# A change to a kernel

A Trainium2 kernel in raw Bass. Each change is traced through the code before it is run; then its result is given, and at the end why.

## The inputs

From the reference program:

~~~python
kernel_name = 'mk_decoder_postln_d1_seqx_r2_0cd444'
~~~

The reference program's inputs, by name, type and shape:

~~~text
x: float32 [8, 512, 512]
ctx_1024: float32 [8, 512, 512]
L0_attn_W: float32 [512, 1536]
L0_xattn_Wq: float32 [512, 1024]
L0_xattn_bq: float32 [1024]
L0_xattn_Wk: float32 [512, 1024]
L0_xattn_bk: float32 [1024]
L0_xattn_Wv: float32 [512, 1024]
L0_xattn_bv: float32 [1024]
L0_xattn_Wo: float32 [1024, 512]
L0_xattn_bo: float32 [512]
L0_ffn_cond: float32 [4, 2048, 256]
L0_ffn_mask: float32 [4, 2048]
L0_ffn_W_shared: float32 [512, 512]
L0_ffn_W_expert: float32 [512, 512]
L0_ffn_W_gate: float32 [512, 7]
L0_ffn_bias: float32 [512]
~~~

## The kernel

This version passes the check below. Parts that the changes do not touch are left out, as marked.

~~~python
import math
from contextlib import ExitStack
import concourse.bass as bass
from concourse import mybir
F32 = mybir.dt.float32
F32R = mybir.dt.float32r
ALU = mybir.AluOpType
ACT = mybir.ActivationFunctionType
AX = mybir.AxisListType
P = 128
HI, LO = 0, 1
EPS = 1e-5
NEG = 9000000000000000.0
TERMS = ((HI, HI), (HI, LO), (LO, HI))
# ... lines 15 to 18 left out
        step = 512 if 4 * math.prod(shape[1:]) >= 512 else 32
# ... lines 20 to 26 left out
def three_pass(nc, out, stationary, moving, depth):
    last = (depth - 1, TERMS[-1])
    for k in range(depth):
        for s, m in TERMS:
            ins = nc.tensor.matmul(out, stationary(s, k), moving(m, k), start=(k == 0 and s == m == HI),
                                   stop=((k, (s, m)) == last))
    return ins
class Norm:
    def __init__(self, sc, T, D, name="norm", credit=0):
        self.T, self.D, self.credit = T, D, credit
# ... lines 37 to 39 left out
        self.summed, self.have_stat, self.step, self.have_var, self.have_std, self.normed, self.passed = (
            sc.sem(f"{name}_{n}") for n in ("summed", "have_stat", "step", "have_var", "have_std", "normed", "passed"))
# ... lines 42 to 45 left out
    VARIANCE_STEPS, STEPS = 6, 11
# ... lines 47 to 49 left out
    def variance(self, nc, b):
# ... lines 51 to 53 left out
        self.link(nc, n, v.tensor_scalar(self.mean[:, :], self.mean[:, :], 0.5, None, ALU.mult))
        self.link(nc, n, v.tensor_tensor(self.t[:, :], st[:, :, 1], st[:, :, 4], ALU.subtract))
        self.link(nc, n, v.tensor_tensor(self.t[:, :], self.t[:, :], self.t[:, :], ALU.mult))
        self.link(nc, n, v.tensor_tensor(self.u[:, :], st[:, :, 2], st[:, :, 5], ALU.add))
        self.link(nc, n, v.tensor_scalar(self.u[:, :], self.u[:, :], 1.0 / self.D, EPS, ALU.mult, ALU.add))
        v.scalar_tensor_tensor(out=self.var[:, :], in0=self.t[:, :], scalar=0.25, in1=self.u[:, :], op0=ALU.mult,
# ... lines 60 to 63 left out
    def inverse(self, nc, b):
# ... lines 65 to 67 left out
        self.link(nc, n, v.tensor_tensor(self.t[:, :], self.r[:, :], self.r[:, :], ALU.mult))
        self.link(nc, n, v.tensor_tensor(self.t[:, :], self.t[:, :], self.var[:, :], ALU.mult))
        self.link(nc, n, v.tensor_scalar(self.t[:, :], self.t[:, :], -0.5, 1.5, ALU.mult, ALU.add))
        self.link(nc, n, v.tensor_tensor(self.r[:, :], self.r[:, :], self.t[:, :], ALU.mult))
    def scale_on_pool(self, nc, b, y):
        nc.gpsimd.wait_ge(self.step, self.STEPS * b + self.STEPS)
        nc.gpsimd.sem_inc(self.passed, 1)
        for i in range(self.T):
            nc.gpsimd.tensor_scalar(y[:, i, :], y[:, i, :], self.mean[:, i:i + 1], self.r[:, i:i + 1], ALU.subtract,
                                    ALU.mult).then_inc(self.normed, 1)
    def scale(self, nc, out, y):
        v = nc.vector
        for i in range(self.T):
            v.tensor_scalar(out[:, i, :], y[:, i, :], self.mean[:, i:i + 1], self.r[:, i:i + 1], ALU.subtract,
                            ALU.mult).then_inc(self.normed, 1)
class Part:
    pass
def wait(eng, sem, n):
    if n > 0:
        eng.wait_ge(sem, n)
class Held:
    def __init__(self, sc, T, D, H, DK, NB):
        self.first, self.second, self.third = (sc.sb(f"{n}_buffer", [P, 2, 4, 512], F32R)
                                               for n in ("first", "second", "third"))
# ... lines 92 to 104 left out
    x2, T = held.x2[:, u, :, :], held.norm2.T
# ... lines 106 to 108 left out
def load_ctx(nc, held, cparts, b):
    for k, loaded in enumerate(held.c_loaded):
        n = 2 * held.first.shape[-1]
        nc.sync.dma_start(as_f32(held.first[:, :, k, :]),
# ... lines 113 to 118 left out
def self_attention(nc, sc, held, banks, x, xT, ctxT, wqT, wkT, wv, wpair, biases, ident, x1, xparts, cparts, wparts,
                   NB, S, D, QSCALE):
    T, K = S // P, D // P
    NWP = len(wparts)
    assert T == 4 and K == 4 and K == NWP and D == S
    sp, pool, act, dve, pe = nc.sync, nc.gpsimd, nc.scalar, nc.vector, nc.tensor
    proj, spsum, tpsum, opsum = banks
    A, WV, qp = held.first, held.second, held.third
# ... lines 127 to 134 left out
    wsp, wraw = sc.sb("wsp", [P, NWP, 2, D], F32R), sc.sb("wraw", [P, NWP, D])
    csp, craw = sc.sb("csp", [P, K, 2, S], F32R), sc.sb("craw", [P, K, S])
# ... lines 137 to 139 left out
    norm = Norm(sc, T, D)
# ... lines 141 to 151 left out
         "passed"))
    (w_loaded, w_scaled, w_hi, w_lo, w_stored, craw_loaded, c_hi, c_lo, c_stored) = (sc.sem(n) for n in (
        "w_loaded", "w_scaled", "w_hi", "w_lo", "w_stored", "craw_loaded", "c_hi", "c_lo", "c_stored"))
    me = Part()
    me.wparts, me.norm, me.x1t_out, me.v_lo, me.lower, me.pt_lo = wparts, norm, x1t_out, v_lo, lower, pt_lo
    me.w_stored, me.c_stored, me.y_stored, me.c_lo, me.cut, me.s_mm = w_stored, c_stored, y_stored, c_lo, cut, s_mm
    def load_xT(b):
        sp.dma_start(xraw[:, :, :], xT[b].rearrange("(k p) n -> p k n", p=P)).then_inc(xT_loaded, 16)
    def load_w(b):
        sp.dma_start(wraw[:, :, :], wpair[b].rearrange("w p n -> p w n")).then_inc(w_loaded, 16)
    def load_c(b):
        sp.dma_start(craw[:, :, :], ctxT[b].rearrange("(k p) n -> p k n", p=P)).then_inc(craw_loaded, 16)
    def store_w(b, w):
        sp.wait_ge(w_lo, NWP * b + w + 1)
        sp.dma_start(wparts[w][b], as_f32(wsp[:, w, :, :])).then_inc(w_stored, 16)
# ... lines 167 to 172 stand in the diff
    def sync_begin():
        for k in range(T):
            for w, src in enumerate((wqT, wkT)):
                sp.dma_start(wide[w][:, k, :], src[k * P:(k + 1) * P, :]).then_inc(loaded[w][k], 16)
        load_xT(0)
        sp.dma_start(wide[2][:, :, :], wv.rearrange("(k p) n -> p k n", p=P)).then_inc(wv_loaded, 16)
        for raw, src in zip(held.raw_b, biases):
            sp.dma_start(raw[:, :], src).then_inc(held.b_loaded, 16)
        load_w(0)
        load_c(0)
    def sync_loads(b):
        if b < NB - 1:
            sp.wait_ge(x_lo, K * b + K)
            load_xT(b + 1)
        if b:
            sp.wait_ge(y_stored, 16 * b)
            sp.wait_ge(x1t_mm, K * b)
        sp.dma_start(y[:, :, :], x[b].rearrange("(t p) d -> p t d", p=P)).then_inc(x_loaded, 16)
# ... lines 191 to 202 stand in the diff
        load_ctx(nc, held, cparts, 0)
        sp.wait_ge(s_mm, T * NB)
        sp.wait_ge(w_stored, 16 * NWP * NB)
        load_half(nc, held.third, wparts[2], 0, held.wv_loaded)
        sp.wait_ge(x_lo, K * NB)
    def sync_next_x1T():
        sp.wait_ge(v_mm, T * NB)
        sp.wait_ge(x1t_stored, 16 * (NB - 1))
        sp.dma_start(as_f32(held.second[:, :, :, :]), xparts[0]).then_inc(held.x_loaded, 16)
    def sync_end():
        sp.wait_ge(y_stored, 16 * NB)
        sp.wait_ge(x1t_stored, 16 * (NB - 1 + K))
    def sync_last_x1T():
        b, dst = NB - 1, xparts[NB - 1].rearrange("p (a k n) -> p a k n", a=2, k=K)
        for k in range(K):
            sp.wait_ge(x1t_out, K * b + k + 1)
            sp.dma_start(dst[:, :, k, :], as_f32(x1t[:, :, k, :])).then_inc(x1t_stored, 16)
    me.sync_begin, me.sync_loads, me.store_y = sync_begin, sync_loads, store_y
    me.sync_next_stage, me.sync_next_x1T, me.sync_last_x1T, me.sync_end = (
        sync_next_stage, sync_next_x1T, sync_last_x1T, sync_end)
    def gpsimd_begin():
        pool.memset(strip[:, :(T - 1) * P], 0.0).then_inc(strip_step, 1)
        pool.memset(strip[:, (T - 1) * P:], 1.0).then_inc(strip_step, 1)
        pool.wait_ge(strip_step, 2)
# ... lines 227 to 249 stand in the diff
    def gpsimd_batch(b):
        for i in range(T):
            pool.wait_ge(have_rden, T * b + i + 1)
            pool.sem_inc(passed, 1)
# ... lines 254 to 262 stand in the diff
        wait(act, s_mm, T * b)
        wait(act, v_mm, T * b)
        for k in range(K):
            act.copy(xp[:, HI, k, :], xraw[:, k, :]).then_inc(x_hi, 1)
    def q_hi_tile(b, m):
        act.wait_ge(q_mm, K * b + m + 1)
        act.copy(qp[:, HI, m, :], proj[:, m % 2, :]).then_inc(q_hi, 1)
    def x1_hi_tile(b, k):
# ... lines 271 to 276 stand in the diff
        for k in range(T):
            for w in range(2):
                act.wait_ge(loaded[w][k], 16)
                act.copy(part[w][:, HI, k, :], wide[w][:, k, :]).then_inc(fold_hi, 1)
        split_x_hi(0)
        for m in range(T):
            act.wait_ge(a_mm, m + 1)
            act.activation(A[:, HI, m, :], fold[m], ACT.Copy, scale=float(D) ** -0.5).then_inc(a_hi, 1)
        q_hi_tile(0, 0)
        act.wait_ge(wv_loaded, 16)
        for k in range(T):
# ... lines 288 to 297 stand in the diff
            wait(act, lower, (T - 1) * b)
            act.activation(prob[:, i, :], ms[:, i, :], ACT.Exp, bias=negmax[:, i:i + 1], scale=-1.0,
                           accum_out=den[:, i:i + 1]).then_inc(prob_exp, 1)
        def v_tile(i):
            act.wait_ge(v_mm, T * b + i + 1)
            wait(act, av_mm, T * b)
            act.copy(vp[:, HI, i, :], proj[:, i % 2, :]).then_inc(v_hi, 1)
        for i in range(T - 1):
            v_tile(i)
        for k in range(T):
            n = (k + 1) * P
            act.wait_ge(t_mm, T * b + k + 1)
            act.copy(pt[:, HI, k, :n], turned_bank(k)[:, :n]).then_inc(pt_hi, 1)
        v_tile(T - 1)
        if b < NB - 1:
            split_x_hi(b + 1)
            q_hi_tile(b + 1, 0)
            norm.root(nc, b)
# ... lines 316 to 320 left out
    me.scalar_begin, me.scalar_batch, me.x1_hi_tile = scalar_begin, scalar_batch, x1_hi_tile
    def split_x_lo(b, ks):
        for k in ks:
            dve.wait_ge(x_hi, K * b + k + 1)
            dve.tensor_tensor(xp[:, LO, k, :], xraw[:, k, :], as_f32(xp[:, HI, k, :]), ALU.subtract).then_inc(x_lo, 1)
    def q_lo_tile(b, m):
        dve.wait_ge(q_hi, K * b + m + 1)
        dve.tensor_tensor(qp[:, LO, m, :], proj[:, m % 2, :], as_f32(qp[:, HI, m, :]), ALU.subtract).then_inc(q_lo, 1)
    def x1_lo_tile(b, k):
# ... lines 330 to 332 left out
    def vector_begin():
# ... lines 334 to 339 left out
        for m in range(T):
            dve.wait_ge(a_hi, m + 1)
            dve.scalar_tensor_tensor(out=A[:, LO, m, :], in0=fold[m], scalar=float(D) ** -0.5,
                                     in1=as_f32(A[:, HI, m, :]), op0=ALU.mult, op1=ALU.subtract).then_inc(a_lo, 1)
# ... lines 344 to 347 left out
        q_lo_tile(0, 0)
# ... lines 349 to 352 left out
        for m in range(1, K):
            q_lo_tile(0, m)
        dve.wait_ge(held.b_loaded, 48)
        for raw, dst, scale in zip(held.raw_b, (held.bks, held.bqs, held.bvs), (1.0, QSCALE, 1.0)):
            halves = dst[:, :].rearrange("p (h b j) -> p h b j", h=2, b=NB)
            for b in range(NB):
                dve.tensor_scalar(halves[:, :, b, :], raw[:, :].rearrange("p (h j) -> p h j", h=2), scale, None,
                                  ALU.mult).then_inc(held.bias_ready, 1)
    def cut_tile(b, i):
        dve.wait_ge(s_mm, T * b + i + 1)
        wait(dve, masked, T * b - T + i + 1)
        wait(dve, prob_exp, T * b - T + i + 1)
        dve.tensor_tensor(upper[:, i, i * P:], spsum[:, i % 2, i * P:], strip[:, (T - 1) * P:(2 * T - 1 - i) * P],
                          ALU.mult).then_inc(cut, 1)
    def left_part(b, j):
# ... lines 368 to 372 left out
        dve.scalar_tensor_tensor(out=y[:, i, :], in0=spsum[:, 0, :], scalar=prob[:, i, 0:1], in1=y[:, i, :],
                                 op0=ALU.mult, op1=ALU.add).then_inc(lower, 1)
    def recip(b, i):
        dve.wait_ge(prob_exp, T * b + i + 1)
        dve.reciprocal(rden[:, i:i + 1], den[:, i:i + 1]).then_inc(have_rden, 1)
    def sum_tile(b, i):
# ... lines 379 to 381 left out
        dve.tensor_tensor(y[:, i, :], opsum[:, i % 2, :], y[:, i, :], ALU.add).then_inc(norm.summed, 1)
    def vector_batch(b):
        for i in range(T):
# ... lines 385 to 387 left out
            dve.tensor_scalar(gone[:, i, i * P:], upper[:, i, i * P:], 0.0, -NEG, ALU.is_equal,
                              ALU.mult).then_inc(is_zero, 1)
            if b and i == 0:
                x1_lo_tile(b - 1, 2)
                x1_lo_tile(b - 1, 3)
# ... lines 393 to 395 left out
            else:
                recip(b, i - 1)
# ... lines 398 to 401 left out
            if 0 < i < T - 1:
                recip(b, i - 1)
        recip(b, T - 1)
# ... lines 405 to 420 left out
        more = b < NB - 1
        if more:
            split_x_lo(b + 1, (0,))
        sum_tile(b, 0)
        if more:
            split_x_lo(b + 1, (1,))
        norm.stats(nc, b, 0, y)
        sum_tile(b, 1)
        if more:
            split_x_lo(b + 1, (2, 3))
        sum_tile(b, 2)
        sum_tile(b, 3)
        for i in range(1, T):
            norm.stats(nc, b, i, y)
        norm.variance(nc, b)
# ... lines 436 to 452 stand in the diff
        else:
            wait(pe, v_lo, T * b - 2 + m + 1)
        def tokens(h, k):
            if m == 0 and h == HI:
                pe.wait_ge(x_lo, K * b + k + 1)
                if b == 0:
                    pe.wait_ge(a_lo, k + 1)
            return xp[:, h, k, :]
        three_pass(nc, proj[:, m % 2, :], lambda h, k: A[:, h, k, m * P:(m + 1) * P], tokens, K).then_inc(q_mm, 1)
    def x1_turn(b, k):
        pe.wait_ge(norm.normed, T * b + T)
        if k < 2:
            pe.wait_ge(pt_lo, T * b + T)
        else:
            pe.wait_ge(x1t_out, K * b + k - 1)
# ... lines 468 to 481 left out
    def score_tile(b, i):
        if i >= 2:
            pe.wait_ge(cut, T * b + i - 1)
        elif i == 0:
            wait(pe, lower, (T - 1) * b)
        else:
            wait(pe, cut, T * b)
# ... lines 489 to 500 left out
    def turn(b, k):
        if k < 2:
            wait(pe, x1t_out, K * b)
        else:
            wait(pe, norm.summed, T * b)
        pe.wait_ge(prob_ready, T * b + k + 1)
        for i in range(k + 1):
            t = pe.transpose(turned_bank(k)[:, i * P:(i + 1) * P], prob[:, i, k * P:(k + 1) * P], ident[:, :])
        t.then_inc(t_mm, 1)
# ... lines 510 to 520 left out
    def av_tile(b, i):
        if i >= 2:
            pe.wait_ge(norm.summed, T * b + i - 1)
# ... lines 524 to 532 left out
    def tensor_batch(b):
# ... lines 534 to 544 left out
        for k in range(T):
            turn(b, k)
# ... lines 547 to 555 left out
    me.tensor_begin, me.tensor_batch, me.x1_turn = tensor_begin, tensor_batch, x1_turn
    return me
def cross_attention(nc, sc, held, banks, before, y_steps, xparts, cparts, wqparts, wkparts, wvparts, woparts, bo, WsT,
                    ident, NB, S, D, H, DK):
    T, K = S // P, D // P
    HALVES, HH = 2, H // 2
# ... lines 562 to 564 left out
    TILES, STEPS, LEAD = T * HH, T * HH // 2, 4
# ... lines 566 to 569 left out
    MADE = [name for name in SLOTS if name[0] != "O"]
# ... lines 571 to 586 left out
    def ahead(g, step, last):
        h, t = divmod(2 * step + LEAD, TILES)
        return [] if h and last else [(g + h, t), (g + h, t + 1)]
    def slot(step, first, last):
        name = SLOTS[step]
        return None if (first and name[0] == "O") or (last and name[-1] == "+") else name
    def head_before(g, step, first):
        return [(g, 2 * step // T - 1)] if step else [] if first else [(g - 1, HH - 1)]
    sp, pool, act, dve, pe = nc.sync, nc.gpsimd, nc.scalar, nc.vector, nc.tensor
    WV, cp, xp = held.third, held.first, held.second
# ... lines 597 to 602 left out
    ks = sc.sb("ks", [P, 2, 2, 2, S], F32R)
# ... lines 604 to 621 left out
    me = Part()
# ... lines 623 to 635 left out
    def double_k(g, name):
        ring = int(name[1]) % 2
        for e in range(2):
            own, other = sides(e)
            sp.wait_ge(proj_lo, split(g, name, e))
            sp.dma_start(as_f32(ks[other, ring, e, :, :]),
                         as_f32(ks[own, ring, e, :, :])).then_inc(k_doubled[e], 16)
# ... lines 643 to 645 left out
    def sync_first():
# ... lines 647 to 650 left out
        before.store_y(NB - 1)
# ... lines 652 to 654 left out
        before.sync_last_x1T()
# ... lines 656 to 662 left out
        before.sync_end()
    def sync_group(g, b, h, opens, closes):
        last = closes and h == HALVES - 1
        nb, nh = (0, h + 1) if closes else (b + 1, h)
        if closes:
            sp.wait_ge(proj_mm, made(g, "V3"))
            if last:
# ... lines 670 to 674 left out
        for name, following in (("K2", (h, 3)), ("K3", (nh, 0))):
            final = last and following[1] == 0
# ... lines 677 to 679 left out
            if name == "K3" and not last:
# ... lines 681 to 685 left out
            if name == "K3" and not last:
                load_x(nb)
        if not last:
# ... lines 689 to 694 left out
        if opens:
            wait(sp, wo_mm, T * g)
            load_half(nc, WO, woparts, h, wo_loaded)
        if not last:
# ... lines 699 to 718 left out
    me.sync_weights, me.sync_all = sync_weights, sync_all
    def norm_tile(g, t):
        n, i = divmod(t, T)
        pool.wait_ge(have_rden, TILES * g + t + 1)
        pool.sem_inc(passed, 1)
        nc.gpsimd.tensor_scalar(prob[:, n % 2, i, :], prob[:, n % 2, i, :], rden[:, n % 2, i:i + 1], 1.0,
                                ALU.mult, ALU.mult).then_inc(p_ready, 1)
    def split_hi(g, j):
        pool.wait_ge(o_sum, HH * g + 2 * j + 2)
        if j == 0:
            wait(pool, wo_mm, T * g)
        pool.sem_inc(passed, 1)
        nc.gpsimd.tensor_scalar(op[:, HI, j, :], osum[:, j % 2, :], 1.0, 1.0, ALU.mult,
                                ALU.mult).then_inc(op_hi, 1)
    def split_lo(g, j):
        pool.wait_ge(op_hi, PAIRS * g + j + 1)
        nc.gpsimd.tensor_tensor(op[:, LO, j, :], osum[:, j % 2, :], as_f32(op[:, HI, j, :]),
                                ALU.subtract).then_inc(op_lo, 1)
    SPLIT_AT = {9: 0, 10: 1, 13: 2}
    def pool_group(g, u, first, last):
        for step in range(STEPS):
            for tile in ahead(g, step, last):
                norm_tile(*tile)
            if step == 0 and not first:
                split_hi(g - 1, PAIRS - 1)
                split_lo(g - 1, PAIRS - 1)
            if step in SPLIT_AT:
                split_hi(g, SPLIT_AT[step])
                split_lo(g, SPLIT_AT[step])
            if last and 2 * step + LEAD == TILES:
                pool.wait_ge(held.bo_loaded, 16)
                add_bo(nc, held, 0, 0)
    def gpsimd_all():
# ... lines 752 to 755 left out
        split_lo(GROUPS - 1, PAIRS - 1)
    me.gpsimd_all = gpsimd_all
    def exp_tile(g, t):
        n, i = divmod(t, T)
        head = HH * g + n
        act.wait_ge(smax, T * head + i + 1)
        if i == 0:
            wait(act, t_mm, T * head - T)
        nc.scalar.activation(prob[:, n % 2, i, :], spsum[:, i % 2, :], ACT.Exp,
                             bias=negmax[:, n % 2, i:i + 1], scale=1.0,
                             accum_out=den[:, n % 2, i:i + 1]).then_inc(p_exp, 1)
    def proj_hi_part(g, name, u):
        bank, j = projp[:, SLOTS.index(name) % 2, :], int(name[1])
        G = g + 1 if name[-1] == "+" else g
        act.wait_ge(proj_mm, made(g, name))
        if name[0] == "V":
            if j == 0:
                wait(act, av_mm, TILES * (G - 1))
            ring = 1 - u if name[-1] == "+" else u
            nc.scalar.copy(vs[:, ring, j, :, 0:DK],
                           bank.rearrange("p (h d) -> p h d", d=DK)).then_inc(proj_hi, 1)
            return
        bias = bks if name[0] == "K" else bqs
        wait(act, s_mm, T * (HH * G + 2 * j - 2))
        for e in range(2):
            rows = sides(e)[0]
            dst = ks[rows, j % 2, e, HI, :] if name[0] == "K" else qs[rows, j % 2, e, :]
            nc.scalar.activation(dst, bank[rows, :], ACT.Identity,
                                 bias=bias[rows, bass.ds(G * PAIRS + j, 1)], scale=1.0).then_inc(proj_hi, 1)
    def pt_hi_tile(g, t):
        act.wait_ge(t_mm, TILES * g + t + 1)
        wait(act, av_mm, TILES * g + t - 1)
        nc.scalar.copy(pt[:, t % 2, HI, :], tpsum[:, t % 2, :]).then_inc(pt_hi, 1)
    def o_first(g, n):
        head = HH * g + n
        act.wait_ge(av_mm, T * head + T)
        wait(act, o_sum, head - 1)
        nc.scalar.activation(opart[sides(n % 2)[0], :], opsum[0:DK, n % 2, :], ACT.Identity,
# ... lines 794 to 808 stand in the diff
                act.wait_ge(held.ws_loaded, 16)
                act.wait_ge(proj_mm, made(g, "Q3"))
                nc.scalar.copy(held.second[:, HI, k, :], held.x2[:, 1, k, :]).then_inc(held.ws_hi, 1)
    def scalar_all():
        act.wait_ge(bias_ready, 3 * NB)
        act.wait_ge(before.lower, (T - 1) * NB)
        proj_hi_part(-1, "V0+", 1)
        before.norm.root(nc, NB - 1)
        act.wait_ge(before.w_stored, 16 * len(before.wparts) * NB)
        proj_hi_part(-1, "K0+", 1)
        proj_hi_part(-1, "Q0+", 1)
        proj_hi_part(-1, "V1+", 1)
        before.x1_hi_tile(NB - 1, 0)
        before.x1_hi_tile(NB - 1, 1)
        proj_hi_part(-1, "V2+", 1)
        before.x1_hi_tile(NB - 1, 2)
        before.x1_hi_tile(NB - 1, 3)
        act.wait_ge(before.c_stored, 16 * NB)
        exp_tile(0, 0)
        exp_tile(0, 1)
        proj_hi_part(-1, "K1+", 1)
        exp_tile(0, 2)
        exp_tile(0, 3)
        proj_hi_part(-1, "Q1+", 1)
        act.wait_ge(before.y_stored, 16 * NB)
# ... lines 834 to 836 left out
    me.scalar_all = scalar_all
    def max_tile(g, t):
        n, i = divmod(t, T)
        dve.wait_ge(s_mm, TILES * g + t + 1)
        nc.vector.tensor_reduce(negmax[:, n % 2, i:i + 1], spsum[:, i % 2, :], AX.X, ALU.max,
                                negate=True).then_inc(smax, 1)
    def recip(g, t):
        n, i = divmod(t, T)
        dve.wait_ge(p_exp, TILES * g + t + 1)
        nc.vector.reciprocal(rden[:, n % 2, i:i + 1], den[:, n % 2, i:i + 1]).then_inc(have_rden, 1)
    def proj_lo_part(g, name, u, heads=(0, 1)):
# ... lines 848 to 856 left out
        for e in heads:
            rows, other = sides(e)
            dve.wait_ge(proj_hi, split(g, name, e))
            if name[0] == "K":
                hi, lo = ks[rows, j % 2, e, HI, :], ks[rows, j % 2, e, LO, :]
# ... lines 862 to 873 left out
    def pt_lo_tile(g, t):
        dve.wait_ge(pt_hi, TILES * g + t + 1)
        nc.vector.tensor_tensor(pt[:, t % 2, LO, :], tpsum[:, t % 2, :], as_f32(pt[:, t % 2, HI, :]),
                                ALU.subtract).then_inc(pt_lo, 1)
    def o_second(g, n):
        head = HH * g + n
        dve.wait_ge(o_part, head + 1)
        wait(dve, op_lo, PAIRS * g + n // 2 - 1)
        rows = sides(n % 2)[0]
        nc.vector.tensor_tensor(osum[rows, n // 2 % 2, :], opsum[DK:P, n % 2, :], opart[rows, :],
                                ALU.add).then_inc(o_sum, 1)
    def finish_slot(g, u, step, first, last):
        name = slot(step, first, last)
        if name and name[0] == "O":
            add_out(g, name)
        elif name:
# ... lines 890 to 902 stand in the diff
                    o_second(*head)
            if last and step in WS_AT:
                k = WS_AT.index(step)
# ... lines 906 to 917 stand in the diff
        before.x1_lo_tile(NB - 1, 1)
        proj_lo_part(-1, "V2+", 1)
        before.x1_lo_tile(NB - 1, 2)
        before.x1_lo_tile(NB - 1, 3)
        max_tile(0, 0)
        max_tile(0, 1)
        proj_lo_part(-1, "K1+", 1)
        max_tile(0, 2)
        recip(0, 0)
        max_tile(0, 3)
        recip(0, 1)
        recip(0, 2)
        recip(0, 3)
        groups(vector_group)
        o_second(GROUPS - 1, HH - 1)
# ... lines 933 to 939 left out
        norm2.scale(nc, x2, x2)
        add_out(GROUPS, "O2")
        add_out(GROUPS, "O3")
    me.vector_all = vector_all
    def bank_free(g, name, first, before=True):
        s = SLOTS.index(name) - 2
        while first and s >= 0 and SLOTS[s][0] == "O":
# ... lines 947 to 949 left out
        if SLOTS[s][0] == "O":
# ... lines 951 to 953 left out
    def project(g, name, u):
# ... lines 955 to 967 left out
        for n, (k, s, m) in enumerate(mms):
# ... lines 969 to 972 left out
            elif name[0] == "Q":
                l, r = wq[:, s, k, :], xp[:, m, k, :]
            elif name[0] == "V":
# ... lines 976 to 981 left out
        ins.then_inc(wo_mm if name[0] == "O" else proj_mm, 1)
    def scores(g, t):
        n, i = divmod(t, T)
        head, j, e = HH * g + n, n // 2, n % 2
        if i == 0:
            pe.wait_ge(proj_lo, split(*pair_slot(g, "Q", j), e))
            pe.wait_ge(k_doubled[e], 16 * (PAIRS * g + j + 1))
        wait(pe, p_exp, T * head + i - 1)
        for m in (HI, LO):
            ins = nc.tensor.matmul(spsum[:, i % 2, :], qs[:, j % 2, e, i * P:(i + 1) * P],
                                   ks[:, j % 2, e, m, :], start=(m == HI), stop=(m == LO))
        ins.then_inc(s_mm, 1)
    def turn(g, t):
        n, k = divmod(t, T)
        head = HH * g + n
        wait(pe, pt_lo, T * head + k - 1)
        for i in range(T):
            if k == 0:
                pe.wait_ge(p_ready, T * head + i + 1)
            ins = nc.tensor.transpose(tpsum[:, k % 2, i * P:(i + 1) * P],
                                      prob[:, n % 2, i, k * P:(k + 1) * P], ident[:, :])
        ins.then_inc(t_mm, 1)
    def values(g, t, u):
        n, k = divmod(t, T)
        head = HH * g + n
        if k == 0:
            wait(pe, o_sum, head - 1)
        if n == 0:
            pe.wait_ge(proj_lo, split(g, "V3") if k == T - 1 else split(g - 1, f"V{k}+"))
        pe.wait_ge(pt_lo, T * head + k + 1)
        for m in (HI, LO):
# ... lines 1013 to 1033 stand in the diff
        project(-1, "K0+", 1)
        bank_free(-1, "Q0+", False)
        project(-1, "Q0+", 1)
        bank_free(-1, "V1+", False)
        project(-1, "V1+", 1)
        before.x1_turn(NB - 1, 0)
        before.x1_turn(NB - 1, 1)
        bank_free(-1, "V2+", False)
        project(-1, "V2+", 1)
        before.x1_turn(NB - 1, 2)
        before.x1_turn(NB - 1, 3)
        pe.wait_ge(before.lower, (T - 1) * NB)
        scores(0, 0)
        scores(0, 1)
        bank_free(-1, "K1+", False)
        project(-1, "K1+", 1)
        scores(0, 2)
        scores(0, 3)
        bank_free(-1, "Q1+", False)
        project(-1, "Q1+", 1)
        pe.wait_ge(before.x1t_out, K * NB)
        pe.wait_ge(before.norm.summed, T * NB)
        groups(tensor_group)
        values(GROUPS - 1, TILES - 2, 1)
        values(GROUPS - 1, TILES - 1, 1)
        for i in range(T):
            if i >= 2:
                pe.wait_ge(wo_out, T * (GROUPS - 1) + i - 1)
            project(GROUPS, f"O{i}", 0)
    me.tensor_all = tensor_all
    return me
def feed_forward(nc, y_in, WeT, Wg, bias, held, ident, out, NB, S, D, NG):
    T, K, RING = S // P, D // P, 2
# ... lines 1067 to 1069 left out
    with ExitStack() as ctx:
# ... lines 1071 to 1085 left out
        (we_loaded, g_zero, g_loaded, w_hi, w_lo, b_loaded, xb_made, t_mm, x2_hi, x2_lo, gate_mm, gate_out, lt_mm,
         g_max, e_done, e_pad, w_step, w_done, prod_mm, z_mid) = (sc.sem(n) for n in (
             "we_loaded", "g_zero", "g_loaded", "w_hi", "w_lo", "b_loaded", "xb_made", "t_mm", "x2_hi", "x2_lo", "gate_mm",
# ... lines 1089 to 1099 left out
        with nc.Block() as block:
            @block.sync
            def _(sp):
# ... lines 1103 to 1108 left out
                def step(b, u, c, more):
                    if more == RING:
# ... lines 1111 to 1113 left out
                    if more:
                        sp.wait_ge(norm3.normed, done(T * b + T))
                        sp.dma_start(out[b].rearrange("(t p) d -> p t d", p=P), z[:, u, :, :]).then_inc(z_stored[u], 16)
                    else:
                        for i in range(T):
                            sp.wait_ge(norm3.normed, done(T * b + i + 1))
# ... lines 1120 to 1124 left out
            def _(pool):
# ... lines 1126 to 1128 left out
                def add_bias(b, u, c):
                    pool.wait_ge(norm2.normed, T * b + T)
# ... lines 1131 to 1137 left out
                def step(b, u, c, more):
                    if more:
                        add_bias(b + 1, (u + 1) % RING, c + (u + 1) // RING)
                    if more == RING:
                        add_bo(nc, held, u, c + 1)
                    if more:
# ... lines 1144 to 1146 left out
            def _(act):
                act.sem_inc(e_done, CREDIT)
                act.sem_inc(gate_out, CREDIT)
                def turn_hi(b, u):
                    for k in range(K):
                        act.wait_ge(t_mm, K * b + k + 1)
                        act.wait_ge(prod_mm, done(T * b - T))
                        nc.scalar.copy(x2T[:, u, HI, k, :], turned[:, k % 2, :]).then_inc(x2_hi, 1)
                def gate_copy(b):
                    act.wait_ge(gate_mm, b + 1)
                    act.wait_ge(lt_mm, done(b))
                    nc.scalar.copy(logitT[:, :], gateT[:, :]).then_inc(gate_out, 1)
                turn_hi(0, 0)
                act.wait_ge(g_loaded, 16)
                nc.scalar.copy(G[:, HI, :, :], graw[:, :, :]).then_inc(w_hi, 1)
                act.wait_ge(we_loaded, 16)
                for k in range(K):
                    nc.scalar.copy(W[EXPERT][:, HI, k, :], raw[:, k, :]).then_inc(w_hi, 1)
                gate_copy(0)
                def step(b, u, c, more):
                    act.wait_ge(g_max, b + 1)
                    act.wait_ge(w_done, done(b))
                    for i in range(T):
                        nc.scalar.activation(e[:, i, :NG], logit[:, i, :NG], ACT.Exp, bias=gneg[:, i:i + 1], scale=1.0,
                                             accum_out=den[:, i:i + 1]).then_inc(e_done, 1)
                    if more:
                        norm2.root(nc, b + 1)
                        turn_hi(b + 1, (u + 1) % RING)
                        gate_copy(b + 1)
                    norm3.root(nc, b)
                batches(act, step)
            @block.vector
            def _(dve):
                for s in (x2_lo, w_done, norm3.summed, norm3.normed):
                    dve.sem_inc(s, CREDIT)
# ... lines 1182 to 1189 stand in the diff
                def gate_max(b):
                    dve.wait_ge(lt_mm, done(b + 1))
                    v.tensor_reduce(gneg[:, :], logit[:, :, :NG], AX.X, ALU.max, negate=True).then_inc(g_max, 1)
                def route_weights(b):
                    count = [WEIGHT_STEPS * b]
                    def link(ins):
                        count[0] = count[0] + 1
                        ins.then_inc(w_step, 1)
                        dve.wait_ge(w_step, count[0])
                    dve.wait_ge(e_done, done(T * b + T))
                    link(v.reciprocal(den[:, :], den[:, :]))
                    for i in range(T):
                        link(v.tensor_scalar(e[:, i, :NG], e[:, i, :NG], den[:, i:i + 1], None, ALU.mult))
                    dve.sem_inc(passed, 1)
                    for i in range(T):
                        v.max(best[:, i, :], e[:, i, :]).then_inc(ranked, 1)
                    dve.wait_ge(ranked, T * b + T)
                    link(v.tensor_tensor(total[:, :], best[:, :, 0], best[:, :, 1], ALU.add))
                    link(v.reciprocal(total[:, :], total[:, :]))
                    for r in range(2):
                        link(v.tensor_tensor(route[:, r, :], best[:, :, r], total[:, :], ALU.mult))
                    v.tensor_tensor(weight[:, :], route[:, 0, :], route[:, 1, :], ALU.add).then_inc(w_done, 1)
                def finish_tile(b, u, i):
                    dve.wait_ge(prod_mm, done(T * b + i + 1))
                    dve.wait_ge(xb_made, T * b + i + 1)
                    if i == 0:
                        dve.wait_ge(w_done, done(b + 1))
                    v.scalar_tensor_tensor(out=z[:, u, i, :], in0=prod[:, i % RING, EXPERT, :], scalar=weight[:, i:i + 1],
                                           in1=z[:, u, i, :], op0=ALU.mult, op1=ALU.add).then_inc(z_mid, 1)
                    dve.wait_ge(z_mid, T * b + i + 1)
# ... lines 1220 to 1226 stand in the diff
                    dve.wait_ge(w_hi, k + 2)
                    v.tensor_tensor(W[EXPERT][:, LO, k, :], raw[:, k, :], as_f32(W[EXPERT][:, HI, k, :]),
                                    ALU.subtract).then_inc(w_lo, 1)
                def step(b, u, c, more):
                    nu = (u + 1) % RING
                    gate_max(b)
                    if more:
                        for i in range(T):
                            norm2.stats(nc, b + 1, i, x2[:, nu])
                    route_weights(b)
                    finish_tile(b, u, 0)
                    if more:
                        norm2.variance(nc, b + 1)
# ... lines 1240 to 1248 stand in the diff
                    norm3.inverse(nc, b)
                    if not more:
                        norm3.scale(nc, z[:, u], z[:, u])
                batches(dve, step)
            @block.tensor
            def _(pe):
                pe.sem_inc(lt_mm, CREDIT)
                pe.sem_inc(prod_mm, CREDIT)
                def turn(b, u, ks):
                    pe.wait_ge(norm2.normed, T * b + T)
                    for k in ks:
                        pe.wait_ge(x2_lo, done(K * b + k - 1))
                        for i in range(T):
                            t = nc.tensor.transpose(turned[:, k % 2, i * P:(i + 1) * P], x2[:, u, i, k * P:(k + 1) * P],
                                                    ident[:, :])
                        t.then_inc(t_mm, 1)
# ... lines 1265 to 1281 left out
                turn(0, 0, range(K))
                pe.wait_ge(w_lo, 1)
                gate(0, 0)
                def step(b, u, c, more):
                    nu = (u + 1) % RING
# ... lines 1287 to 1292 left out
                    if more:
                        turn(b + 1, nu, range(0, 2))
                    product(b, u, 3, SHARED)
                    if more:
                        turn(b + 1, nu, range(2, K))
                    product(b, u, 3, EXPERT).then_inc(prod_mm, 1)
                    if more:
                        gate(b + 1, nu)
                batches(pe, step)
def decoder_layer(nc, x, xT, ctxT, wqT, wkT, wv, wpair, bq, bk, bv, bo, WsT, WeT, Wg, bias, out):
    NB, S, D = x.shape
# ... lines 1304 to 1306 left out
    wparts = [nc.dram_tensor(f"{n}_scratch", [NPAIR, P, 2 * D], F32).ap() for n in ("wq", "wk", "wv", "wo")]
    with ExitStack() as ctx:
# ... lines 1309 to 1311 left out
        with ExitStack() as attention:
# ... lines 1313 to 1319 left out
            with nc.Block() as block:
# ... lines 1321 to 1348 left out
                def _(dve):
                    own.vector_begin()
                    for b in range(NB):
                        own.vector_batch(b)
# ... lines 1353 to 1362 left out
def kernel(x, ctx_1024, L0_attn_W, L0_xattn_Wq, L0_xattn_bq, L0_xattn_Wk, L0_xattn_bk, L0_xattn_Wv, L0_xattn_bv,
# ... lines 1364 to 1368 left out
    D, H, DK = x.shape[2], 16, 64
    K, PAIRS = D // P, H * DK // P
# ... lines 1371 to 1389 left out
~~~

## The check

Each version is built for the chip and then run in the instruction-level simulator with its race detector on. The run must end, and the outputs must be finite and agree with the reference within bounds. A version can fail by a data race, a semaphore race, a deadlock, NaN or inf, wrong values, a read of memory that it has not written, or a refusal by the build. The simulator fills memory that was never written with NaN and refuses most reads of bytes that still belong to an earlier tile.

## Change 1, to the kernel above

~~~diff
--- before.py
+++ after.py
@@ -167,6 +167,10 @@
     def store_c(b):
         sp.wait_ge(c_lo, K * (b + 1))
         sp.dma_start(cparts[b], as_f32(csp[:, :, :, :])).then_inc(c_stored, 16)
+    def store_parts(b):
+        for w in range(NWP):
+            store_w(b, w)
+        store_c(b)
     def store_y(b):
         sp.wait_ge(norm.normed, T * b + T)
         sp.dma_start(x1[b].rearrange("(t p) d -> p t d", p=P), y[:, :, :]).then_inc(y_stored, 16)
@@ -191,12 +195,15 @@
         if b:
             sp.wait_ge(x1t_out, K * b)
             sp.dma_start(xparts[b - 1], as_f32(x1t[:, :, :, :])).then_inc(x1t_stored, 16)
-        for w in range(NWP):
-            store_w(b, w)
-        store_c(b)
+        if b == 0:
+            store_parts(0)
+            load_w(1)
+            load_c(1)
         if b < NB - 1:
-            load_w(b + 1)
-            load_c(b + 1)
+            store_parts(b + 1)
+        if b < NB - 2:
+            load_w(b + 2)
+            load_c(b + 2)
     def sync_next_stage():
         sp.wait_ge(q_mm, K * NB)
         sp.wait_ge(c_stored, 16 * NB)
@@ -227,23 +234,15 @@
         tri = strip[:, (T - 1) * P:T * P]
         pool.affine_select(out=tri, in_=tri, compare_op=ALU.is_ge, fill=0.0, base=0, pattern=[[1, P]],
                            channel_multiplier=-1).then_inc(strip_step, 1)
-        split_w(0)
-        split_c(0)
-    def split_w(b):
-        pool.wait_ge(w_loaded, 16 * (b + 1))
-        pool.tensor_scalar(wraw[:, 0, :], wraw[:, 0, :], QSCALE, 1.0, ALU.mult, ALU.mult).then_inc(w_scaled, 1)
-        pool.wait_ge(w_scaled, b + 1)
-        wait(pool, w_stored, 16 * NWP * b)
+        split_lo(0)
+    def split_lo(b):
         for w in range(NWP):
-            pool.tensor_scalar(wsp[:, w, HI, :], wraw[:, w, :], 1.0, 1.0, ALU.mult, ALU.mult).then_inc(w_hi, 1)
             pool.wait_ge(w_hi, NWP * b + w + 1)
+            if w == 0:
+                pool.wait_ge(w_scaled, b + 1)
             pool.tensor_tensor(wsp[:, w, LO, :], wraw[:, w, :], as_f32(wsp[:, w, HI, :]),
                                ALU.subtract).then_inc(w_lo, 1)
-    def split_c(b):
-        pool.wait_ge(craw_loaded, 16 * (b + 1))
-        wait(pool, c_stored, 16 * b)
         for k in range(K):
-            pool.tensor_scalar(csp[:, k, HI, :], craw[:, k, :], 1.0, 1.0, ALU.mult, ALU.mult).then_inc(c_hi, 1)
             pool.wait_ge(c_hi, K * b + k + 1)
             pool.tensor_tensor(csp[:, k, LO, :], craw[:, k, :], as_f32(csp[:, k, HI, :]),
                                ALU.subtract).then_inc(c_lo, 1)
@@ -254,9 +253,7 @@
             pool.tensor_scalar(prob[:, i, :], prob[:, i, :], rden[:, i:i + 1], 1.0, ALU.mult,
                                ALU.mult).then_inc(prob_ready, 1)
         if b < NB - 1:
-            split_w(b + 1)
-            pool.wait_ge(norm.normed, T * b + T)
-            split_c(b + 1)
+            split_lo(b + 1)
     me.gpsimd_begin, me.gpsimd_batch = gpsimd_begin, gpsimd_batch
     def split_x_hi(b):
         act.wait_ge(xT_loaded, 16 * b + 16)
@@ -271,6 +268,17 @@
         act.wait_ge(x1t_mm, K * b + k + 1)
         wait(act, x1t_stored, 16 * b)
         act.copy(x1t[:, HI, k, :], tpsum[:, k % 2, :]).then_inc(x1t_hi, 1)
+    def split_parts_hi(b):
+        act.wait_ge(w_loaded, 16 * (b + 1))
+        act.activation(wraw[:, 0, :], wraw[:, 0, :], ACT.Copy, scale=QSCALE).then_inc(w_scaled, 1)
+        act.wait_ge(w_scaled, b + 1)
+        wait(act, w_stored, 16 * NWP * b)
+        for w in range(NWP):
+            act.copy(wsp[:, w, HI, :], wraw[:, w, :]).then_inc(w_hi, 1)
+        act.wait_ge(craw_loaded, 16 * (b + 1))
+        wait(act, c_stored, 16 * b)
+        for k in range(K):
+            act.copy(csp[:, k, HI, :], craw[:, k, :]).then_inc(c_hi, 1)
     def turned_bank(k):
         return tpsum[:, k, :] if k < 2 else opsum[:, k - 2, :]
     def scalar_begin():
@@ -288,10 +296,13 @@
             act.copy(WV[:, HI, k, :], wide[2][:, k, :]).then_inc(wv_hi, 1)
         for m in range(1, K):
             q_hi_tile(0, m)
+        split_parts_hi(0)
     def scalar_batch(b):
         if b:
             x1_hi_tile(b - 1, 2)
             x1_hi_tile(b - 1, 3)
+        if b < NB - 1:
+            split_parts_hi(b + 1)
         for i in range(T):
             act.wait_ge(masked, T * b + i + 1)
             wait(act, t_mm, T * b)
@@ -436,17 +447,18 @@
         if b < NB - 1:
             q_lo_tile(b + 1, 0)
             norm.inverse(nc, b)
+            q_lo_tile(b + 1, 1)
             norm.scale(nc, y, y)
-            q_lo_tile(b + 1, 1)
             q_lo_tile(b + 1, 2)
             q_lo_tile(b + 1, 3)
             x1_lo_tile(b, 0)
             x1_lo_tile(b, 1)
-    def vector_last_norm():
+    def vector_last_inverse():
         norm.inverse(nc, NB - 1)
+    def vector_last_scale():
         norm.scale(nc, y, y)
-    me.vector_begin, me.vector_batch, me.x1_lo_tile, me.vector_last_norm = (
-        vector_begin, vector_batch, x1_lo_tile, vector_last_norm)
+    me.vector_begin, me.vector_batch, me.x1_lo_tile, me.vector_last_inverse, me.vector_last_scale = (
+        vector_begin, vector_batch, x1_lo_tile, vector_last_inverse, vector_last_scale)
     def q_tile(b, m):
         if m >= 2:
             pe.wait_ge(q_lo, K * b + m - 1)
@@ -794,15 +806,20 @@
                              bias=bvs[:, bass.ds(head, 1)], scale=1.0).then_inc(o_part, 1)
     def scalar_group(g, u, first, last):
         for step in range(STEPS):
-            for tile in ahead(g, step, last):
-                exp_tile(*tile)
-            name = slot(step, first, last)
-            if name and name[0] != "O":
-                proj_hi_part(g, name, u)
+            name, tiles = slot(step, first, last), ahead(g, step, last)
+            if name:
+                for tile in tiles:
+                    exp_tile(*tile)
+                if name[0] != "O":
+                    proj_hi_part(g, name, u)
+            elif tiles:
+                exp_tile(*tiles[0])
             if step % 2 == 0:
                 for head in head_before(g, step, first):
                     o_first(*head)
             pt_hi_tile(g, 2 * step)
+            if tiles and not name:
+                exp_tile(*tiles[1])
             pt_hi_tile(g, 2 * step + 1)
             if last and step in WS_AT:
                 k = WS_AT.index(step)
@@ -890,13 +907,14 @@
             proj_lo_part(g, name, u)
     def vector_group(g, u, first, last):
         for step in range(STEPS):
-            for tile in ahead(g, step, last):
+            name, tiles = slot(step, first, last), ahead(g, step, last)
+            for tile in tiles if name else tiles[:1]:
                 max_tile(*tile)
             if step:
                 finish_slot(g, u, step - 1, first, last)
             else:
                 proj_lo_part(g - 1, SLOTS[-1], 1 - u)
-            for tile in ahead(g, step, last):
+            for tile in tiles if name else tiles[:1]:
                 recip(*tile)
             if step % 2 == 0:
                 for head in head_before(g, step, first):
@@ -906,12 +924,17 @@
                 dve.wait_ge(held.ws_hi, k + 1)
                 nc.vector.tensor_tensor(held.second[:, LO, k, :], held.x2[:, 1, k, :],
                                         as_f32(held.second[:, HI, k, :]), ALU.subtract).then_inc(held.ws_lo, 1)
+            if tiles and not name:
+                max_tile(*tiles[1])
             pt_lo_tile(g, 2 * step)
+            if tiles and not name:
+                recip(*tiles[1])
             pt_lo_tile(g, 2 * step + 1)
     def vector_all():
         proj_lo_part(-1, "V0+", 1)
-        before.vector_last_norm()
+        before.vector_last_inverse()
         proj_lo_part(-1, "K0+", 1)
+        before.vector_last_scale()
         proj_lo_part(-1, "Q0+", 1)
         proj_lo_part(-1, "V1+", 1)
         before.x1_lo_tile(NB - 1, 0)
@@ -1013,21 +1036,29 @@
             ins = nc.tensor.matmul(opsum[:, n % 2, :], vs[:, u, k, n, :], pt[:, k % 2, m, :],
                                    start=(k == 0 and m == HI), stop=(k == T - 1 and m == LO))
         ins.then_inc(av_mm, 1)
+    def values_before(g, u, first, t):
+        if t >= 2:
+            values(g, t - 2, u)
+        elif not first:
+            values(g - 1, TILES + t - 2, 1 - u)
     def tensor_group(g, u, first, last):
         for step in range(STEPS):
-            for tile in ahead(g, step, last):
-                scores(*tile)
-            name = slot(step, first, last)
+            name, tiles = slot(step, first, last), ahead(g, step, last)
             if name:
+                for tile in tiles:
+                    scores(*tile)
                 bank_free(g, name, first)
                 project(g, name, u)
-            for t in (2 * step - 2, 2 * step - 1):
-                if step:
-                    values(g, t, u)
-                elif not first:
-                    values(g - 1, TILES + t, 1 - u)
-            turn(g, 2 * step)
-            turn(g, 2 * step + 1)
+                for t in (2 * step, 2 * step + 1):
+                    values_before(g, u, first, t)
+                for t in (2 * step, 2 * step + 1):
+                    turn(g, t)
+            else:
+                for e, t in enumerate((2 * step, 2 * step + 1)):
+                    if tiles:
+                        scores(*tiles[e])
+                    values_before(g, u, first, t)
+                    turn(g, t)
     def tensor_all():
         pe.wait_ge(before.v_lo, T * NB)
         project(-1, "V0+", 1)
@@ -1182,8 +1213,8 @@
                 nc.vector.memset(e[:, :, :], 0.0).then_inc(e_pad, 1)
                 dve.wait_ge(e_pad, 1)
                 v = nc.vector
-                def turn_lo(b, u):
-                    for k in range(K):
+                def turn_lo(b, u, ks):
+                    for k in ks:
                         dve.wait_ge(x2_hi, K * b + k + 1)
                         v.tensor_tensor(x2T[:, u, LO, k, :], turned[:, k % 2, :], as_f32(x2T[:, u, HI, k, :]),
                                         ALU.subtract).then_inc(x2_lo, 1)
@@ -1220,7 +1251,7 @@
                     v.tensor_tensor(z[:, u, i, :], prod[:, i % RING, SHARED, :], z[:, u, i, :],
                                     ALU.add).then_inc(norm3.summed, 1)
                     norm3.stats(nc, b, i, z[:, u])
-                turn_lo(0, 0)
+                turn_lo(0, 0, range(K))
                 dve.wait_ge(w_hi, 1)
                 v.tensor_tensor(G[:, LO, :, :], graw[:, :, :], as_f32(G[:, HI, :, :]), ALU.subtract).then_inc(w_lo, 1)
                 for k in range(K):
@@ -1240,9 +1271,11 @@
                         norm2.inverse(nc, b + 1)
                         norm2.scale(nc, x2[:, nu], x2[:, nu])
                     finish_tile(b, u, 1)
+                    if more:
+                        turn_lo(b + 1, nu, range(0, 2))
                     finish_tile(b, u, 2)
                     if more:
-                        turn_lo(b + 1, nu)
+                        turn_lo(b + 1, nu, range(2, K))
                     finish_tile(b, u, 3)
                     dve.wait_ge(norm3.normed, done(T * b))
                     norm3.variance(nc, b)
~~~

### Trace

1. Diff by hunk.
- Sync: `store_parts` groups the stores. `sync_loads(0)` stores parts 0, loads w and c 1, then stores parts b+1 and loads b+2. Semaphores: `w_stored`, `c_stored`, `w_loaded`, `craw_loaded`.
- Pool: HI splits and the QSCALE scaling leave. `split_lo` keeps the LO halves of `wsp` and `csp`, and the wait on `norm.normed` goes.
- Act: `split_parts_hi` takes `w_scaled`, `w_hi` and `c_hi`.
- Vector: `q_lo_tile(b+1,1)` precedes `norm.scale`. The last norm is split around K0+.
- Cross groups: in steps with `name` None, the second tile of `ahead` moves later on Act, Vector and PE.
- Feed-forward: `turn_lo` is split into ks 0-1 and 2-3.

2. Are `wraw` and `wsp` guarded after moving to Act? Act waits `w_loaded` 16(b+1), scales, waits `w_scaled` b+1, waits `w_stored` 64b, then copies. Pool's LO write waits `w_hi`, which follows Act's `w_stored` wait, so the removed pool wait is carried along. `load_w(1)` follows `store_w`'s `w_lo` waits 1..4, each after Pool's read, itself after Act's. The c side is the same: `c_hi`, `c_lo` 4, `c_stored` 16. The act scaling reads and writes SBUF fp32 in place with an immediate scale, which is legal.

3. Can the early `store_parts(1)` hang the sync queue? It waits `w_lo` 5..8 and `c_lo` 8. Pool reaches `split_lo(1)` after batch 0's four `have_rden`. Act reaches `split_parts_hi(1)` at the start of batch 0, needing `w_loaded` 32, issued earlier in `sync_loads(0)`. x for batch 0 is issued before the stores. No printed wait leads back to `store_y(0)`. Shared DMA semaphores: parts 1 start only after `w_stored` reached 64, so no wait is met by a mixture.

4. Vector moves in self-attention. `q_lo_tile(b+1,1)` needs `q_hi` of tile 1, from `q_mm`; `q_tile` with m=1 waits on `v_lo`, not `normed`. PE's order against `x1_turn` is in left-out lines. For the last norm, K0+ on Vector needs `proj_mm` for K0+. PE issues it right after V0+, before `x1_turn`. Whether its weights are loaded ahead of `store_y(NB-1)` is in left-out lines.

5. Feed-forward: `turn_lo(…, range(0,2))` after `finish_tile(1)` needs `x2_hi` from Act, which needs `t_mm`. PE's `turn(b+1,nu,range(0,2))` comes before `product(b,u,3,SHARED)`. Act's `done(T*b-T)` wait on `prod_mm` for b+1 asks for batch b-1+1's count, done(T*b); that is no product past the previous batch. ks 2-3 follow finish_tile 2, and `finish_tile(3)` still comes last. No loop is visible.

6. Cross groups, an ordinary nameless step s with tiles t0=2s+4, t1=2s+5.
- PE: scores(t0) needs `p_exp` of tile 2s+2, from step s-1. values(2s-2) needs its `pt_lo`, from s-1. turn(2s) needs `pt_lo` of 2s-2. scores(t1) needs exp of 2s+3, from s-1. values(2s-1) and turn(2s+1) follow.
- Act at even s: `o_first` needs `av_mm` 2s of the group, that is values(2s-1). PE reaches it without anything from Act's step s.
- Vector: max(t0), recip(t0), o_second, max(t1), pt_lo(2s), recip(t1), pt_lo(2s+1). Act: exp(t0), o_first, pt_hi(2s), exp(t1), pt_hi(2s+1).
These interlock forward. Step 0 of the first group and middle steps close. Steps 14 and 15 of the last group have `tiles == []`.

7. Does the WS work of the last group still fit? Act at step s in `WS_AT`, after both `pt_hi_tile` calls, copies `held.second[:, HI, k, :]` and increments `held.ws_hi`. Vector at the same s runs `dve.wait_ge(held.ws_hi, k + 1)` before the new `max_tile(*tiles[1])`. If s is nameless with tiles, Act must first finish `exp_tile(*tiles[1])`, whose `act.wait_ge(smax, …)` needs exactly that max. The Vector max sits behind the `ws_hi` wait. Act waits on `smax`, Vector waits on `ws_hi`: a cycle. Before the change both max tiles were issued at the head of the step, so the wait was harmless.

8. Is such a step in `WS_AT`? `WS_AT` and `SLOTS` are left out, but printed waits bound them. Act's copy waits for Q3's `proj_mm`. Scores of head 6 (tile 24) come at step 10 and need Q3's `proj_lo`. Vector finishes slot s-1 during step s, after max(t0), so Q3 is at slot 8 or earlier. The "+" names called in the prologue are V0+, K0+, Q0+, V1+, V2+, K1+, Q1+. K0+ waits `s_mm` through head 5 (tile 23, step 9). K1+ waits `s_mm` through head 7 (tile 31, step 13). Four O slots and V3, K2, Q2, K3, Q3 make nine, filling 0 to 8 if all O slots precede the step-9 split, which waits `wo_mm` T*g. Then steps 9 to 15 are all "+" and nameless when `last`. `ahead` is empty only at 14 and 15.

9. WS has K = 4 chunks, one per step by `WS_AT.index(step)`. Steps safe from the cycle are a named one at or after Q3, or 14 and 15. Four chunks would need two named steps at or after Q3, by step 8. An ordinary run of late steps includes one of 9 to 13 and meets the cycle. This inference rests on the unseen tuple, so it is not complete proof.

10. Weighing. The part splits, the sync order and the ordinary tile interleave close with printed waits. The strongest fault is the `ws_hi`/`smax` cycle in the last group, certain on every schedule once a `WS_AT` step lies in 9 to 13. The forecast is a deadlock between Act and Vector there. The remaining chance of passing lies in an unusual placement of `WS_AT`.

Verdict before the run: it deadlocks (chance of passing: 24 in 100).

### Result

The version deadlocked.

~~~text
DeadlockException: Deadlock detected!
simulate(): machine quiescent with 18 timeline(s) still parked — deadlock:
  core 0 I-12803: parked on SemWait { wait: SyncWait { sync_type: semaphore, id: 109, ant_name: Some("all_ws_hi"), wait_mode: sem_ge_imm, wait_value: Some(1), wait_reg: None }, receive_overhead_ns: 7 }
  core 0 I-25259: parked on SemWait { wait: SyncWait { sync_type: semaphore, id: 201, ant_name: Some("c_pt_lo"), wait_mode: sem_ge_imm, wait_value: Some(503), wait_reg: None }, receive_overhead_ns: 29 }
  core 0 I-3055: parked on SemWait { wait: SyncWait { sync_type: semaphore, id: 197, ant_name: Some("c_have_rden"), wait_mode: sem_ge_imm, wait_value: Some(508), wait_reg: None }, receive_overhead_ns: 8 }
[cut]
~~~

## Trying a fix

Step 7 found this cycle. `all_ws_hi` at 1 is Vector's parked wait for chunk 0. `c_pt_lo` at 503 and `c_have_rden` at 508 need last-group tiles 22 and 27, both handled by Vector after that wait in step 11. The message is cut before Act's `smax` wait.

~~~diff
--- before.py
+++ after.py
@@ -920,4 +920,6 @@
                 for head in head_before(g, step, first):
                     o_second(*head)
+            if tiles and not name:
+                max_tile(*tiles[1])
             if last and step in WS_AT:
                 k = WS_AT.index(step)
@@ -925,6 +927,4 @@
                 nc.vector.tensor_tensor(held.second[:, LO, k, :], held.x2[:, 1, k, :],
                                         as_f32(held.second[:, HI, k, :]), ALU.subtract).then_inc(held.ws_lo, 1)
-            if tiles and not name:
-                max_tile(*tiles[1])
             pt_lo_tile(g, 2 * step)
             if tiles and not name:
~~~

The second max now precedes the `held.ws_hi` wait, so Act can finish `exp_tile(*tiles[1])`, `pt_hi_tile(g, 2 * step + 1)` and the copy. The turn behind that last copy needs `pt_lo` only from the previous step. All counts and buffers stay the same, and the interleaving survives. The risk is a fault in the feed-forward part or in the unseen tail, which the deadlock kept from running; its printed waits close, so passing is likely. Chance of passing: 87 in 100.

The patched version passed the check.

The run confirms the cure: the simulated kernel now ends without a race and with values within bounds; the patched version was not run on a chip. The patch adds no wait and gives up no part of the change. In a `WS_AT` step only the second `max_tile` goes back ahead of the subtraction. By reading, the whole `WS_AT` block could also stand after `pt_lo_tile(g, 2 * step + 1)`. No hunk of the change was tested alone.

## Why change 1 failed

The deciding rule is that an in-order engine cannot issue, behind a wait, the instruction that the wait's partner needs first. The Trainium skill's page "TensorE: Matmul & The Clock Gate" gives the ScalarE and VectorE queues as strict FIFO. A chip would hang too (not run).

The trace in hindsight. The forecast before the run was right, and step 7 decided it. Steps 8 and 9 rested on the left-out `WS_AT` and `SLOTS`; the message places the stall at step 11, inside their range of 9 to 13. Step 9 called its inference incomplete, and the result settles that a `WS_AT` step is nameless with tiles. The patched version passes with the changes of steps 2 to 6 untouched, which settles for the simulator the doubts that step 4 left on PE order and weight loading. It settles nothing for a chip.

To carry over. When an instruction is moved later in an in-order engine's program, check every wait it now stands behind, and whether the partner engine's increment for that wait needs the moved instruction first, in the special last-group branches too.
